# Causal score tiles: narrower mask matmuls, query tiles 1 and 2 issued together, and row maxima taken per tile

A Trainium2 kernel in raw Bass, reviewed for correctness before it was run.

## The reference

~~~python
import numpy as np
import jax
import jax.numpy as jnp
def _softmax(x, axis=-1):
    return jax.nn.softmax(x, axis=axis)
def _gelu(x):
    return jax.nn.gelu(x, approximate=True)
def _silu(x):
    return jax.nn.silu(x)
def _sigmoid(x):
    return jax.nn.sigmoid(x)
def _layernorm(x, axis=-1, eps=1e-05):
    m = jnp.mean(x, axis=axis, keepdims=True)
    v = jnp.var(x, axis=axis, keepdims=True)
    return (x - m) / jnp.sqrt(v + eps)
def _scatter_add(tgt, idx, src, axis=0):
    return tgt.at[idx].add(src)
def _segment_sum(src, seg, n):
    return jax.ops.segment_sum(src, seg, n)
kernel_name = 'mk_prb_d1_jaxref_r4_178328'
def setup_inputs(seed: int=0):
    np.random.seed(seed)
    _w = jnp.asarray
    def _L0_attn_setup():
        import jax, jax.numpy as jnp
        import numpy as np
        B, T, C = (64, 64, 256)
        N_HEAD, HEAD_SIZE, KV_RANK = (16, 64, 128)
        BLOCK_SIZE = 64
        key = jax.random.key(seed)
        ks = jax.random.split(key, 5)
        HD = N_HEAD * HEAD_SIZE
        def init(k, shape):
            fan_in = shape[0]
            bound = 1.0 / np.sqrt(fan_in)
            return jax.random.uniform(k, shape, jnp.float32, -bound, bound)
        return {'x': jax.random.normal(ks[0], (B, T, C), jnp.float32), 'w_kv_down': init(ks[1], (C, KV_RANK)), 'w_kv_up': init(ks[2], (KV_RANK, 2 * HD)), 'w_q': init(ks[3], (C, HD)), 'w_out': init(ks[4], (HD, C))}
    _L0_attn_in = _L0_attn_setup()
    def _L0_ffn_setup():
        import jax, jax.numpy as jnp
        import numpy as np
        H = 256
        I = 128
        E = 8
        K = 2
        SI = I * 2
        B, S = (2, 256)
        def _mlp(x, gw, uw, dw):
            return jax.nn.silu(x @ gw.T) * (x @ uw.T) @ dw.T
        key = jax.random.key(seed)
        ks = jax.random.split(key, 9)
        s = 0.02
        return {'x': jax.random.normal(ks[0], (B, S, H), jnp.float32), 'gate_w': jax.random.normal(ks[1], (E, H), jnp.float32) * s, 'lb_bias': jnp.zeros((E,), jnp.float32), 'expert_gate_w': jax.random.normal(ks[2], (E, I, H), jnp.float32) * s, 'expert_up_w': jax.random.normal(ks[3], (E, I, H), jnp.float32) * s, 'expert_down_w': jax.random.normal(ks[4], (E, H, I), jnp.float32) * s, 'shared_gate_w': jax.random.normal(ks[5], (SI, H), jnp.float32) * s, 'shared_up_w': jax.random.normal(ks[6], (SI, H), jnp.float32) * s, 'shared_down_w': jax.random.normal(ks[7], (H, SI), jnp.float32) * s}
    _L0_ffn_in = _L0_ffn_setup()
    _d = {'L0_attn_x': _L0_attn_in['x'], 'L0_attn_w_kv_down': _L0_attn_in['w_kv_down'], 'L0_attn_w_kv_up': _L0_attn_in['w_kv_up'], 'L0_attn_w_q': _L0_attn_in['w_q'], 'L0_attn_w_out': _L0_attn_in['w_out'], 'L0_ffn_gate_w': _L0_ffn_in['gate_w'], 'L0_ffn_lb_bias': _L0_ffn_in['lb_bias'], 'L0_ffn_expert_gate_w': _L0_ffn_in['expert_gate_w'], 'L0_ffn_expert_up_w': _L0_ffn_in['expert_up_w'], 'L0_ffn_expert_down_w': _L0_ffn_in['expert_down_w'], 'L0_ffn_shared_gate_w': _L0_ffn_in['shared_gate_w'], 'L0_ffn_shared_up_w': _L0_ffn_in['shared_up_w'], 'L0_ffn_shared_down_w': _L0_ffn_in['shared_down_w']}
    _x0 = _d['L0_attn_x']
    _d['L0_attn_x'] = jax.random.normal(jax.random.fold_in(jax.random.key(seed), 1), (8, 512, 256), dtype=_x0.dtype)
    del _x0
    return _d
def reference(L0_attn_x, L0_attn_w_kv_down, L0_attn_w_kv_up, L0_attn_w_q, L0_attn_w_out, L0_ffn_gate_w, L0_ffn_lb_bias, L0_ffn_expert_gate_w, L0_ffn_expert_up_w, L0_ffn_expert_down_w, L0_ffn_shared_gate_w, L0_ffn_shared_up_w, L0_ffn_shared_down_w):
    def _L0_attn_ref(x, w_kv_down, w_kv_up, w_q, w_out):
        import jax, jax.numpy as jnp
        import numpy as np
        B, T, C = (64, 64, 256)
        N_HEAD, HEAD_SIZE, KV_RANK = (16, 64, 128)
        BLOCK_SIZE = 64
        Bx, Tx, Cx = x.shape
        HD = N_HEAD * HEAD_SIZE
        latent_kv = x @ w_kv_down
        kv = latent_kv @ w_kv_up
        k, v = (kv[..., :HD], kv[..., HD:])
        k = k.reshape(Bx, Tx, N_HEAD, HEAD_SIZE)
        v = v.reshape(Bx, Tx, N_HEAD, HEAD_SIZE)
        q = (x @ w_q).reshape(Bx, Tx, N_HEAD, HEAD_SIZE)
        scale = HEAD_SIZE ** (-0.5)
        att = jnp.einsum('bqhd,bkhd->bhqk', q, k) * scale
        causal = jnp.tril(jnp.ones((Tx, Tx), dtype=bool))
        att = jnp.where(causal, att, -jnp.inf)
        att = jax.nn.softmax(att, axis=-1)
        y = jnp.einsum('bhqk,bkhd->bqhd', att, v)
        y = y.reshape(Bx, Tx, HD)
        return y @ w_out
    def _L0_ffn_ref(x, gate_w, lb_bias, expert_gate_w, expert_up_w, expert_down_w, shared_gate_w, shared_up_w, shared_down_w):
        import jax, jax.numpy as jnp
        import numpy as np
        H = 256
        I = 128
        E = 8
        K = 2
        SI = I * 2
        B, S = (2, 256)
        def _mlp(x, gw, uw, dw):
            return jax.nn.silu(x @ gw.T) * (x @ uw.T) @ dw.T
        b, s, h = x.shape
        xf = x.reshape(-1, h)
        logits = xf @ gate_w.T + lb_bias
        scores = jax.nn.sigmoid(logits.astype(jnp.float32))
        topw, topi = jax.lax.top_k(scores, K)
        topw = (topw / (topw.sum(-1, keepdims=True) + 1e-08)).astype(x.dtype)
        out = jnp.zeros_like(xf)
        for e in range(E):
            m = topi == e
            sel = m.any(axis=-1)
            cnt = m.sum()
            wmean = (topw * m).sum() / jnp.maximum(cnt, 1).astype(topw.dtype)
            y = _mlp(xf, expert_gate_w[e], expert_up_w[e], expert_down_w[e])
            out = out + jnp.where(sel[:, None], y * wmean, jnp.zeros((), x.dtype))
        out = out.reshape(b, s, h)
        out = out + _mlp(x, shared_gate_w, shared_up_w, shared_down_w)
        return out
    x = L0_attn_x
    xn = _layernorm(x, axis=-1)
    x = x + _L0_attn_ref(xn, L0_attn_w_kv_down, L0_attn_w_kv_up, L0_attn_w_q, L0_attn_w_out) + _L0_ffn_ref(xn, L0_ffn_gate_w, L0_ffn_lb_bias, L0_ffn_expert_gate_w, L0_ffn_expert_up_w, L0_ffn_expert_down_w, L0_ffn_shared_gate_w, L0_ffn_shared_up_w, L0_ffn_shared_down_w)
    return x
_drawn_inputs = setup_inputs
def setup_inputs(seed=0):
    import zlib
    import numpy as np
    out = dict(_drawn_inputs(seed))
    spreads = {'L0_ffn_lb_bias': (0.0, 0.8)}
    factors = {'L0_attn_w_q': 32.606,
     'L0_ffn_gate_w': 7.838,
     'L0_ffn_expert_gate_w': 6.781,
     'L0_ffn_expert_up_w': 6.696,
     'L0_ffn_expert_down_w': 6.707,
     'L0_ffn_shared_gate_w': 3.38,
     'L0_ffn_shared_up_w': 3.345,
     'L0_ffn_shared_down_w': 3.349,
     'L0_attn_w_kv_down': 4.183,
     'L0_attn_w_kv_up': 3.732,
     'L0_attn_w_out': 3.748}
    for name, (base, spread) in spreads.items():
        noise = np.random.default_rng([zlib.crc32(name.encode()), seed]).standard_normal(out[name].shape)
        drawn = base * np.exp(spread * noise) if base else spread * noise
        out[name] = jnp.asarray(drawn.astype(out[name].dtype))
    for name, factor in factors.items():
        out[name] = (out[name] * factor).astype(out[name].dtype)
    return out
~~~

## The kernel before

This version passed the check below.

Parts that the change does not touch are left out, as marked.

~~~python
from contextlib import ExitStack
import concourse.bass as bass
from concourse import mybir
F32 = mybir.dt.float32
F32R = mybir.dt.float32r
BF16 = mybir.dt.bfloat16
U32 = mybir.dt.uint32
ALU = mybir.AluOpType
ACT = mybir.ActivationFunctionType
AX = mybir.AxisListType
NBATCH = 8
T = 512
C = 256
NH = 16
NE = 8
NW = NE + 2
EPS = 1e-5
MB = 512
NBLK = 23
TOKENS = NBATCH * T
NHT = NBATCH * NH
PT_AT = [0, 512, 1152, 1024]
PT_Z = 896
PT_W = 1408
P_AT = [0, 128, 384, 768]
SPLIT_ORDER = [NE, NE + 1] + list(range(NE))
ROUTE_SUMS = 23
ROUTE_GAP = 12
ROUTE_OPS = 60
LAG = {"exp": 2, "pt": 3, "ya": 2, "y": 5, "yh": 7, "yl": 8, "q": 2, "k": 1, "v": 3, "sg": 2, "h": 0, "hh": 4, "hl":
       8, "bt": 2, "rr": 3, "rb": 9, "max": 0, "pth": 0, "yb": 1}
AT = {"query": (0.3, 1.3), "key": (2.3, 2.6), "value": (1.7, 3.0), "out_part": (4.0, 1.3), "stats": -3.7, "scale":
      -2.9, "rows": -1.3, "first": 53.0, "last": 177.0, "split": 0.9, "shared0": 19.0}
HELD = {"scores": 3, "transposes": 4, "attend": 4, "query": 3, "key": 4, "value": 3, "gate_up": 4, "out_part": 1,
        "down": 2, "recip_rows": 1, "block_rows": 4}
TAKERS = ("norm_rows", "gate_logits", "gate_columns", "latent", "query", "key", "value", "out_part", "gate_up", "down",
# ... lines 37 to 45 left out
def work_order():
# ... lines 47 to 84 left out
    for i in range(3):
        at(17.5, "ring_load", i)
    first_block, last_block = AT["first"], AT["last"]
    plan = [((32 * b + 9) if b else AT["shared0"], [("s", b, 0), ("s", b, 1)]) for b in range(NBATCH)]
    plan += [(first_block + j * (last_block - first_block) / (NBLK - 1), [("r", j)]) for j in range(NBLK)]
    plan.sort(key=lambda x: x[0])
    now = 0
    for start, group in plan:
        k0 = len(items)
        groups.append((k0, len(group)))
        for item in group:
            now = max(now + 2.5, start)
            k = len(items)
            items.append(item + (len(groups) - 1,))
# ... lines 99 to 111 left out
    for b in range(NBATCH):
        own = b >= 5
        if not own:
            at(32 * b + 38, "store", b)
        f = max(fix_at, 32 * b + 34) if own else fix_at
        f = min(f, 2 * NHT + 4)
        fix_at = f + 8
        at(f, "rows_load", b)
        if not own:
            at(f, "aside_load", b)
        at(max(f + 4, 32 * b + 38 if own else 0), "combine", b)
    put("norm_stats", 0)
    put("split_w", "d")
# ... lines 125 to 130 left out
    def place(u, end):
# ... lines 132 to 139 left out
        if u < 0:
            tick(3)
    for P in range(min(fill) // 4, max(fill) // 4 + 1):
        end = P > NHT // 2
        if 0 <= P < NHT // 2:
            put("recip", P)
        if 0 <= P + 1 < NHT // 2:
            for j in range(2):
                put("scores", P + 1, j)
                tick()
        place(4 * P, end)
        for h in range(2):
            n = 2 * P - 1 + h
            if h:
                if 0 <= P + 1 < NHT // 2:
                    put("scores", P + 1, 2)
                    tick()
                place(4 * P + 2, end)
# ... lines 158 to 160 left out
            if 0 <= P < NHT // 2:
                for j in range(3):
                    put("transposes", n + 1, j)
                    tick()
                if not h:
                    put("recip_rows", P)
                    tick()
# ... lines 168 to 182 left out
def attention_moe_kernel(nc, x, w_q, w_kvd, w_kvu, w_out, gate_w, lb_bias, w_moe, consts, out):
    ctx = ExitStack()
    with ctx:
        def sb(name, shape, dt=F32):
            return ctx.enter_context(nc.sbuf_tensor(name, shape, dt))
        def new_sem(name):
            return ctx.enter_context(nc.semaphore("s_" + name))
        wqH = sb("wqH", [128, 2, 1024], F32R)
        wqL = sb("wqL", [128, 2, 1024], F32R)
        wkH = sb("wkH", [128, 1024], F32R)
        wkL = sb("wkL", [128, 1024], F32R)
        wvH = sb("wvH", [128, 1024], F32R)
        wvL = sb("wvL", [128, 1024], F32R)
        wdH = sb("wdH", [128, 2, 128], F32R)
        wdL = sb("wdL", [128, 2, 128], F32R)
        woH = sb("woH", [128, 8, 256], F32R)
        woL = sb("woL", [128, 8, 256], F32R)
        wr = sb("wr", [128, 3, 2, 768], F32R)
        xs = sb("xs", [128, 2, 2, 512], F32R)
        xg = sb("xg", [128, 2, 2, 512], F32R)
        lat = sb("lat", [128, 2, 512], F32R)
        vv = sb("vv", [128, 2, 4, 4, 128], F32R)
        qk = sb("qk", [128, 2, 2, 2, 512], F32R)
        pp = sb("pp", [128, 4, 1280])
        ptH = sb("ptH", [128, PT_W], F32R)
        ptL = sb("ptL", [128, PT_W], F32R)
        rb = sb("rb", [128, 512])
        yf = sb("yf", [128, 512])
        yy = sb("yy", [128, 2, 2, 512], F32R)
        acc = sb("acc", [128, 3, 4, 256])
        xr = sb("xr", [128, 4, 256])
        hf = sb("hf", [128, 2, 512])
        hh = sb("hh", [128, 3, 2, 512], F32R)
        ident = sb("ident", [128, 128])
        identb = sb("identb", [128, 2, 128], BF16)
        maskb = sb("maskb", [128, 2, 256], BF16)
        gw = sb("gw", [128, 2, 8])
        gwH = sb("gwH", [128, 2, 8], F32R)
        gwL = sb("gwL", [128, 2, 8], F32R)
        lb = sb("lb", [128, 8])
        ones = sb("ones", [128, 128])
        st = sb("st", [128, 4, 6])
        mv = sb("mv", [128, 4, 2])
        ve = sb("ve", [128, 4])
        half = sb("half", [128, 4])
        rstd = sb("rstd", [128, 4])
        nmax = sb("nmax", [128, 4, 4])
        rs = sb("rs", [128, 4, 8])
        rr = sb("rr", [128, 4, 8])
        rrT = sb("rrT", [8, 2, 128])
        lg = sb("lg", [128, 32, 8])
        kc = sb("kc", [128, 136])
        m1 = sb("m1", [128, 32])
        m2 = sb("m2", [128, 32])
        m3 = sb("m3", [128, 32])
        e1 = sb("e1", [128, 8])
        wm = sb("wm", [128, 8])
        PS = [ctx.enter_context(nc.psum_tensor(f"PS{i}", [128, 512], F32)) for i in range(8)]
        xs_d = nc.dram_tensor("xs_scratch", [NBATCH, 128, 2048], F32)
        wm_d = nc.dram_tensor("wm_scratch", [NW * 128, 1536], F32)
        xn_d = nc.dram_tensor("xn_scratch", [TOKENS, C], F32)
        id_d = nc.dram_tensor("id_scratch", [NBLK * MB, 1], F32)
        y_d = nc.dram_tensor("y_scratch", [NBLK * MB, C], F32)
        rr_d = nc.dram_tensor("rr_scratch", [4, 2, 4, 128], F32)
        part_d = nc.dram_tensor("part_scratch", [TOKENS, C], F32)
# ... lines 248 to 265 left out
        p_xt, p_lgt, p_lgc, p_tot, p_idt, p_lat, p_q, p_k, p_v = (
            new_sem("p_" + n) for n in ("xt", "lgt", "lgc", "tot", "idt", "lat", "q", "k", "v"))
        p_S, p_T, p_rb, p_PV, p_out, p_bt, p_gu, p_dn = (
            new_sem("p_" + n) for n in ("S", "T", "rb", "PV", "out", "bt", "gu", "dn"))
        a_whi, a_xth, a_lgr, a_sig, a_lat, a_q, a_k, a_v, a_exp, a_pt, a_rb, a_yb, a_yh, a_wo = (
            new_sem("a_" + n) for n in ("whi", "xth", "lgr", "sig", "lat", "q", "k", "v", "exp", "pt", "rb", "yb", "yh",
                                        "wo"))
        a_wm, a_bt, a_tanh, a_hh, a_ys = (new_sem("a_" + n) for n in ("wm", "bt", "tanh", "hh", "ys"))
        v_cst, v_wlo, v_st, v_mv, v_xn, v_xtl, v_lg, v_ro, v_tot, v_tokens, v_lat, v_q, v_k, v_v = (
            new_sem("v_" + n) for n in ("cst", "wlo", "st", "mv", "xn", "xtl", "lg", "ro", "tot", "tokens", "lat", "q",
                                        "k", "v"))
        v_max, v_pt, v_rr, v_ya, v_bt, v_sg, v_h, v_add, v_fx = (
            new_sem("v_" + n) for n in ("max", "pt", "rr", "ya", "bt", "sg", "h", "add", "fx"))
        g_cst, g_ve, g_rstd, g_xn, g_wm, g_wo, g_y, g_yl, g_hl = (
            new_sem("g_" + n) for n in ("cst", "ve", "rstd", "xn", "wm", "wo", "y", "yl", "hl"))
# ... lines 281 to 303 left out
        def last_add(b):
            return max(fixed[b, 0], fixed[b, 1])
        def split_done(i):
            q = SPLIT_ORDER.index(i)
# ... lines 308 to 310 left out
        released_by = {
            "scores": lambda P, jh: (a_exp, 8 * P + (2, 4, 5, 6, 7, 8)[jh]),
            "transposes": lambda n, j: (v_pt, 3 * n + j + 1),
            "norm_rows": lambda b, c: (v_xtl, 2 * b + c + 1),
# ... lines 315 to 332 left out
        for at_tick, t in enumerate(ticks):
            for piece in t:
                if piece[0] == "totals":
                    takers = [("totals", 0, 0), ("totals", 1, 0)]
                elif piece[0] == "scores":
                    takers = [("scores", piece[1], 2 * piece[2]), ("scores", piece[1], 2 * piece[2] + 1)]
                elif piece[0] in released_by:
                    takers = [(tuple(piece) + (0, 0))[:3]]
# ... lines 341 to 347 left out
        def bank(*piece):
            return bank_of[piece]
        def released(*piece):
            before = before_of[piece]
            if not before:
                return g_cst, 1
            return released_by[before[0]](*before[1:])
# ... lines 355 to 372 left out
        ROUTE = ["s", "w", "c0", "c1", "A", "tot", "pos", "tri"]
# ... lines 374 to 392 left out
        def out_w(c):
            s = slice(c * 1024, c * 1024 + 1024)
            return (w_out[:, s],) + tuple(a[:, :, :].rearrange("p c n -> p (c n)")[:, s] for a in (woH, woL))
        def rows128(d):
            return d.rearrange("(t p) c -> p t c", p=128)
        def tile2(g):
            return g[:, :].rearrange("p (t n) -> p t n", t=2)
        def S_tiles(j):
            return (0, 1) if j == 0 else (j + 1,)
        def exps(n, t):
            P, h = divmod(n, 2)
            return 8 * P + (1 + 2 * h, 2 + 2 * h, 5 + h, 7 + h)[t]
        def f32(a):
            return a.bitcast(F32)
        def sync_program(e):
            w = Waits(e)
            e.dma_start(x_in(0), rows128(x[0])).then_inc(d_xin[0], 16)
            e.dma_start(ident[:, :], consts[:, 0:128]).then_inc(d_ident, 16)
            e.dma_start(hf[:, 0, 0:384], consts[:, 0:384]).then_inc(d_mask, 16)
            e.dma_start(hf[0:64, 1, 0:384], consts[64:128, 0:384]).then_inc(d_mask, 16)
            e.dma_start(hf[64:128, 1, 0:384], consts[0:64, 0:384]).then_inc(d_mask, 16)
            e.dma_start(gw[:, :, :], gate_w).then_inc(d_gw, 16)
            e.dma_start(lb[:, :], lb_bias).then_inc(d_lb, 16)
# ... lines 416 to 518 left out
                        e.dma_start(rows128(out[i]), acc[:, 2, :, :]).then_inc(d_fstore, 16)
                    else:
                        e.dma_start(rows128(out[i]), acc[:, i % 2, :, :]).then_inc(d_store[i % 2], 16)
                elif kind == "w_out" and lag == 0:
                    if i:
                        w.wait_ge(g_wo, 1)
                    else:
                        w.wait_ge(v_wlo, whi_at["k"])
                    e.dma_start(acc[:, 0, :, :].rearrange("p t n -> p (t n)"), out_w(i)[0]).then_inc(d_wout, 16)
            w.wait_ge(d_fstore, 16 * 5)
            w.wait_ge(d_store[0], 16 * 4)
            w.wait_ge(d_store[1], 16 * 4)
        def tensor_program(e):
            w = Waits(e)
            def three(o, pairs, first=True, last=True):
                for i, (aH, aL, bH, bL) in enumerate(pairs):
                    e.matmul(o, aH, bH, start=first and i == 0, stop=False)
                    e.matmul(o, aH, bL, start=False, stop=False)
                    done = e.matmul(o, aL, bH, start=False, stop=last and i == len(pairs) - 1)
                return done
            for lag, kind, i, j in walk():
                if lag:
                    continue
                if kind in released_by and kind not in ("totals", "scores"):
                    g = bank(kind, i, j)
                    free = released(kind, i, j)
                if kind == "scores":
                    w.wait_ge(v_q, i + 1)
                    w.wait_ge(v_k, i + 1)
                    w.wait_ge(v_cst, 4)
                    banks = [bank(kind, i, 2 * j + h) for h in range(2)]
                    for h in range(2):
                        w.wait_ge(*released(kind, i, 2 * j + h))
                    kH, qH = qk[:, i % 2, 0, 0, :], qk[:, i % 2, 0, 1, :]
                    kL, qL = qk[:, i % 2, 1, 0, :], qk[:, i % 2, 1, 1, :]
                    for t in S_tiles(j):
                        n = max(256, 128 * (t + 1))
                        at = 256 if t == 1 else 0
                        q = slice(128 * t, 128 * t + 128)
                        for a, m, first in ((qH, kH, True), (qH, kL, False), (qL, kH, False)):
                            for h in range(2):
                                r = slice(64 * h, 64 * h + 64)
                                e.matmul(banks[h][:, at:at + n], a[r, q], m[r, 0:n], start=first, stop=False)
                        m0, mn = (at, 256) if t == 0 else (at + 128 * t, 128)
                        for u in range(2):
                            for h in range(2):
                                r = slice(64 * h, 64 * h + 64)
                                done = e.matmul(banks[h][:, m0:m0 + mn], identb[r, u, :], maskb[r, u, 0:mn], start=False,
                                                stop=u == 1)
                                if u == 1 and t == S_tiles(j)[-1]:
                                    done.then_inc(p_S, 1)
                elif kind == "transposes":
                    w.wait_ge(*free)
                    for kt, q0, at in ([(j, j, 0)] if j < 2 else [(3, 3, 0), (2, 2, 128)]):
                        for t in range(q0, 4):
                            w.wait_ge(a_exp, exps(i, t))
                            o = g[:, at + 128 * (t - q0):at + 128 * (t - q0) + 128]
                            done = e.transpose(o, pp[:, i % 4, P_AT[t] + 128 * kt:P_AT[t] + 128 * kt + 128], ident[:, :])
                    done.then_inc(p_T, 1)
                elif kind == "attend":
                    Gr = i // 4
                    w.wait_ge(v_v, 2 * Gr + 2)
                    w.wait_ge(v_pt, 3 * i + 1)
                    w.wait_ge(*free)
                    for kt in range(4):
                        w.wait_ge(v_pt, 3 * i + min(kt, 2) + 1)
                        q0, at, n = ((0, 0, 512), (128, 512, 384), (256, 1152, 256), (256, 896, 256))[kt]
                        for m in (ptH, ptL):
                            done = e.matmul(g[:, q0:q0 + n], vv[:, Gr % 2, kt, i % 4, :], m[:, at:at + n],
                                            start=kt == 0 and m is ptH, stop=kt == 3 and m is ptL)
                    done.then_inc(p_PV, 1)
                elif kind == "recip_rows":
                    w.wait_ge(v_rr, i + 1)
                    w.wait_ge(*free)
                    e.transpose(g[0:8, 0:128], rr[:, i % 4, :], ident[:, :]).then_inc(p_rb, 1)
                elif kind == "query":
                    b, p = divmod(i, 8)
                    s = slice(p * 128, p * 128 + 128)
                    w.wait_ge(*xs_ready(b))
                    w.wait_ge(v_wlo, whi_at["q1"])
# ... lines 599 to 601 left out
                elif kind == "key":
                    b, p = divmod(i, 8)
                    s = slice(p * 128, p * 128 + 128)
                    w.wait_ge(v_lat, b + 1)
                    w.wait_ge(v_wlo, whi_at["k"])
                    w.wait_ge(*free)
                    three(g[:, :], [(wkH[:, s], wkL[:, s], lat[:, 0, :], lat[:, 1, :])]).then_inc(p_k, 1)
                elif kind == "value":
                    b, g4 = divmod(i, 4)
                    s = slice(g4 * 256, g4 * 256 + 256)
                    w.wait_ge(v_lat, b + 1)
                    w.wait_ge(v_wlo, whi_at["v"])
                    w.wait_ge(*free)
                    for n in range(2):
                        t = slice((2 * j + n) * 128, (2 * j + n) * 128 + 128)
                        done = three(g[:, n * 256:n * 256 + 256], [(lat[:, 0, t], lat[:, 1, t], wvH[:, s], wvL[:, s])])
                    done.then_inc(p_v, 1)
                elif kind == "latent":
                    w.wait_ge(*xs_ready(i))
# ... lines 621 to 624 left out
                elif kind == "out_part":
# ... lines 626 to 629 left out
                    for n in range(2):
                        t = slice((2 * j + n) * 128, (2 * j + n) * 128 + 128)
                        done = three(g[:, 256 * n:256 * n + 256],
                                     [(yy[:, p, 0, t], yy[:, p, 1, t], woH[:, 2 * g4 + p, :], woL[:, 2 * g4 + p, :])
                                      for p in range(2)])
                    done.then_inc(p_out, 1)
                elif kind == "norm_rows":
                    w.wait_ge(*scaled(i))
                    w.wait_ge(d_ident, 16)
                    w.wait_ge(*free)
                    for t in range(4):
                        done = e.transpose(g[:, t * 128:t * 128 + 128], x_in(i)[:, t, j * 128:j * 128 + 128], ident[:, :])
                    done.then_inc(p_xt, 1)
                elif kind == "gate_logits":
                    w.wait_ge(v_xtl, 2 * i + 2)
                    w.wait_ge(v_cst, 2)
                    w.wait_ge(*free)
                    three(g[0:8, :], [(gwH[:, c, :], gwL[:, c, :]) + xT_part(i, c) for c in range(2)]).then_inc(p_lgt, 1)
                elif kind == "gate_columns":
                    w.wait_ge(a_lgr, i + 1)
                    w.wait_ge(*free)
                    for t in range(4):
                        done = e.transpose(g[:, 8 * t:8 * t + 8], hf[0:8, 1, 128 * t:128 * t + 128], ident[0:8, 0:8])
                    done.then_inc(p_lgc, 1)
                elif kind == "totals":
                    g, g2 = bank("totals", 0, 0), bank("totals", 1, 0)
                    w.wait_ge(v_ro, ROUTE_SUMS)
                    w.wait_ge(g_cst, 1)
                    w.wait_ge(d_tri, 16)
                    w.wait_ge(*released("totals", 0, 0))
                    w.wait_ge(*released("totals", 1, 0))
                    e.matmul(g[:, 0:256], ones[:, :], rv("A"), start=True, stop=True)
                    e.matmul(g[:, 256:512], rv("tri", 128), rv("A"), start=True, stop=True).then_inc(p_tot, 1)
                    e.matmul(g2[:, 0:8], ones[:, :], e1[:, :], start=True, stop=True).then_inc(p_tot, 1)
                elif kind == "tokens_columns":
                    w.wait_ge(d_idl, 16)
# ... lines 666 to 668 left out
                elif kind == "block_rows":
                    w.wait_ge(d_xr, 64 * i + 64)
                    w.wait_ge(*free)
                    for t in range(4):
                        done = e.transpose(g[:, t * 128:t * 128 + 128], xr[:, t, j * 128:j * 128 + 128], ident[:, :])
                    done.then_inc(p_bt, 1)
                elif kind == "gate_up":
                    item = items[i]
# ... lines 677 to 688 left out
                elif kind == "down":
# ... lines 690 to 692 left out
                    for n in range(2):
                        t = slice((2 * j + n) * 128, (2 * j + n) * 128 + 128)
                        done = three(g[:, 256 * n:256 * n + 256],
                                     [(hh[:, k % 3, 0, t], hh[:, k % 3, 1, t], wr[:, k % 3, 0, 512:768],
                                       wr[:, k % 3, 1, 512:768]) for k in range(k0, k0 + n_items)])
                    done.then_inc(p_dn, 1)
        def scalar_program(e):
            w = Waits(e)
            def copy(o, i):
                return e.activation(o, i, ACT.Copy)
            for lag, kind, i, j in walk():
# ... lines 704 to 722 left out
                elif kind == "gate_logits" and lag == 0:
                    w.wait_ge(p_lgt, i + 1)
                    if i:
                        w.wait_ge(p_lgc, i)
                    copy(hf[0:8, 1, :], bank(kind, i, j)[0:8, :]).then_inc(a_lgr, 1)
                elif kind == "routing" and lag == 0:
                    w.wait_ge(v_lg, NBATCH)
# ... lines 730 to 732 left out
                    e.activation(rv("s"), lgf, ACT.Exp, scale=-1.0).then_inc(a_sig, 1)
                elif kind == "latent" and lag == 0:
                    w.wait_ge(p_lat, i + 1)
                    if i:
                        w.wait_ge(p_k, 8 * i)
                        w.wait_ge(p_v, 8 * i)
                    copy(lat[:, 0, :], bank(kind, i, j)[:, :]).then_inc(a_lat, 1)
                elif kind == "query" and lag == 0:
                    w.wait_ge(p_q, i + 1)
                    if i >= 2:
                        w.wait_ge(p_S, 6 * (i - 1))
                    copy(qk[:, i % 2, 0, 1, :], bank(kind, i, j)[:, :]).then_inc(a_q, 1)
                elif kind == "key" and lag == 0:
                    w.wait_ge(p_k, i + 1)
                    if i >= 2:
                        w.wait_ge(p_S, 6 * (i - 1))
                    e.activation(qk[:, i % 2, 0, 0, :], bank(kind, i, j)[:, :], ACT.Copy, scale=0.125).then_inc(a_k, 1)
                elif kind == "value" and lag == 0:
                    w.wait_ge(p_v, 2 * i + j + 1)
                    if i >= 2:
                        w.wait_ge(p_PV, 4 * (i - 2) + 4)
                    copy(vv[:, i % 2, 2 * j:2 * j + 2, :, 0:64],
                         bank(kind, i, j)[:, :].rearrange("p (t h n) -> p t h n", t=2, h=4)).then_inc(a_v, 1)
                elif kind == "scores" and lag == LAG["exp"]:
                    for h in range(2):
                        g = bank(kind, i, 2 * j + h)
                        w.wait_ge(v_max, 6 * i + 2 * j + h + 1)
                        for t in S_tiles(j):
                            n = 128 * (t + 1)
                            at = 256 if t == 1 else 0
                            b = 2 * (i % 2) + h
                            if i >= 2:
                                w.wait_ge(p_T, 3 * (2 * (i - 2) + h) + min(t, 2) + 1)
                            else:
                                w.wait_ge(v_wlo, whi_at["q1"])
                            if i >= 4:
                                w.wait_ge(v_rr, i - 3)
                            e.activation(pp[:, b, P_AT[t]:P_AT[t] + n], g[:, at:at + n], ACT.Exp,
                                         bias=nmax[:, b, t:t + 1],
                                         accum_out=rs[:, i % 4, 2 * t + h:2 * t + h + 1]).then_inc(a_exp, 1)
                elif kind == "transposes" and lag == LAG["pth"]:
                    at, n = ((0, 512), (512, 384), (1024, 384))[j]
                    w.wait_ge(p_T, 3 * i + j + 1)
                    if i:
                        w.wait_ge(p_PV, i)
                    else:
                        w.wait_ge(g_cst, 4)
                    copy(ptH[:, at:at + n], bank(kind, i, j)[:, 0:n]).then_inc(a_pt, 1)
                elif kind == "recip_rows" and lag == 0:
                    w.wait_ge(p_rb, i + 1)
                    if i >= 2:
                        w.wait_ge(d_rr, 16 * i - 16)
                    copy(rrT[:, i % 2, :], bank(kind, i, j)[0:8, 0:128]).then_inc(a_rb, 1)
                elif kind == "attend" and lag == LAG["yb"]:
                    P, h = divmod(i, 2)
                    w.wait_ge(p_PV, i + 1)
                    if P:
                        w.wait_ge(g_yl, P)
                    copy(yf[64 * h:64 * h + 64, :], bank(kind, i, j)[64:128, :]).then_inc(a_yb, 1)
                elif kind == "attend" and lag == LAG["yh"] and i % 2:
                    P = i // 2
# ... lines 794 to 802 left out
                elif kind == "gate_up" and lag == 0 and j == 0:
# ... lines 804 to 806 left out
                    else:
                        w.wait_ge(p_lgc, NBATCH)
                    e.activation(hf[:, i % 2, :], bank(kind, i, j)[:, :], ACT.Tanh, scale=0.5).then_inc(a_tanh, 1)
                elif kind == "gate_up" and lag == LAG["hh"] and j == 1:
                    w.wait_ge(v_h, i + 1)
                    if i >= 3:
                        w.wait_ge(p_dn, down_done(i - 3))
                    else:
                        w.wait_ge(d_wmd[0], 16 * (NW // 2))
                        w.wait_ge(d_wmd[1], 16 * (NW // 2))
                    copy(hh[:, i % 3, 0, :], hf[:, i % 2, :]).then_inc(a_hh, 1)
                elif kind == "down" and lag == 0 and items[groups[i][0]][0] == "r":
                    b = items[groups[i][0]][1]
# ... lines 820 to 825 left out
        def route_ops(e, w):
# ... lines 827 to 840 left out
            def reduce(o, a, op):
                own()
                e.tensor_reduce(o, a, AX.X, op).then_inc(v_ro, 1)
            def recip(o):
                own()
# ... lines 846 to 861 left out
            yield
            reduce(m1[:, :], rv3("s"), ALU.max)
            yield
            for k, m in enumerate((m1, m2)):
                if k:
                    own()
                    e.scalar_tensor_tensor(rv("s"), rv("c0"), -4.0, rv("s"), ALU.mult, ALU.add).then_inc(v_ro, 1)
                    yield
                    reduce(m2[:, :], rv3("s"), ALU.max)
                    yield
                tt(rv3(f"c{k}"), rv3("s"), bm(m), ALU.is_equal)
                yield
                tt(rv3(f"c{k}"), rv3(f"c{k}"), bt(rank), ALU.mult)
                yield
                reduce(m3[:, :], rv3(f"c{k}"), ALU.max)
                yield
                tt(rv3(f"c{k}"), rv3(f"c{k}"), bm(m3), ALU.is_equal)
# ... lines 879 to 912 left out
            n_tok = rv(a_)[:, 248:256]
            ts(e1[:, :], n_tok, 1.0, None, ALU.max)
            yield
            recip(e1[:, :])
# ... lines 917 to 945 left out
                yield
            tb = rv("tot", 8 * NBLK).rearrange("p (a b) -> p a b", b=8)
            be = rv("A", NBLK)
            tt(tb, upto.unsqueeze(1).to_broadcast([128, NBLK, 8]), jc.unsqueeze(2).to_broadcast([128, NBLK, 8]), ALU.is_le)
            yield
            reduce(be, tb, ALU.add)
            yield
            ts(be, be, float(NE - 1), 128.0, ALU.min, ALU.mult)
            yield
            own()
            e.tensor_scalar(be, be, pcol, None, ALU.add).then_inc(v_ro, 1)
            yield
            cp(row_of, be)
            assert count[0] == ROUTE_OPS, count[0]
            yield
        def vector_program(e):
            w = Waits(e)
            route = route_ops(e, w)
            def low(o, a, hi):
                return e.tensor_tensor(o, a, f32(hi), ALU.subtract)
            w.wait_ge(d_gw, 16)
            e.tensor_copy(gwH[:, :, :], gw[:, :, :]).then_inc(v_cst, 1)
            w.wait_ge(v_cst, 1)
            low(gwL[:, :, :], gw[:, :, :], gwH[:, :, :]).then_inc(v_cst, 1)
            w.wait_ge(d_mask, 48)
            e.tensor_copy(identb[:, :, :], hf[:, :, 0:128]).then_inc(v_cst, 1)
            e.tensor_copy(maskb[:, :, :], hf[:, :, 128:384]).then_inc(v_cst, 1)
            for lag, kind, i, j in walk():
                if kind == "norm_stats" and lag == 0:
                    a = x_in(i)
                    w.wait_ge(d_xin[i % 2], 16 * (i // 2 + 1))
                    if i:
                        w.wait_ge(v_mv, 4 * i)
                    for t in range(4):
                        e.bn_stats(st[:, t, :], a[:, t, :]).then_inc(v_st, 1)
                    if i:
                        w.wait_ge(*scaled(i - 1))
                        w.wait_ge(g_ve, i)
                    for t in range(4):
                        w.wait_ge(v_st, 4 * i + t + 1)
                        e.bn_aggr(mv[:, t, :], st[:, t, :]).then_inc(v_mv, 1)
                elif kind == "norm_scale" and lag == 0 and i == 0:
                    a = x_in(i)
                    w.wait_ge(g_rstd, i + 1)
                    for t in range(4):
                        e.tensor_scalar(a[:, t, :], a[:, t, :], mv[:, t, 0:1], rstd[:, t:t + 1], ALU.subtract,
                                        ALU.mult).then_inc(v_xn, 1)
                elif kind == "split_w" and lag == 0:
                    raw, _, oH, oL = raw_w[i]
                    w.wait_ge(a_whi, whi_at[i])
                    low(oL, raw, oH).then_inc(v_wlo, 1)
                elif kind == "norm_rows" and lag == 1:
                    oH, oL = xT_part(i, j)
# ... lines 999 to 1017 left out
                elif kind == "tokens_columns" and lag == 0:
                    w.wait_ge(p_idt, 1)
                    w.wait_ge(v_ro, ROUTE_OPS)
                    e.tensor_copy(token_of, bank(kind, i, j)[:, 0:4 * NBLK]).then_inc(v_tokens, 1)
                elif kind == "latent" and lag == 1:
                    w.wait_ge(a_lat, i + 1)
                    low(lat[:, 1, :], bank(kind, i, j)[:, :], lat[:, 0, :]).then_inc(v_lat, 1)
                elif kind == "query" and lag == LAG["q"]:
                    w.wait_ge(a_q, i + 1)
                    low(qk[:, i % 2, 1, 1, :], bank(kind, i, j)[:, :], qk[:, i % 2, 0, 1, :]).then_inc(v_q, 1)
                elif kind == "key" and lag == LAG["k"]:
                    w.wait_ge(a_k, i + 1)
                    e.scalar_tensor_tensor(qk[:, i % 2, 1, 0, :], bank(kind, i, j)[:, :], 0.125, f32(qk[:, i % 2, 0, 0, :]),
                                           ALU.mult, ALU.subtract).then_inc(v_k, 1)
                elif kind == "value" and lag == LAG["v"]:
                    w.wait_ge(a_v, 2 * i + j + 1)
                    low(vv[:, i % 2, 2 * j:2 * j + 2, :, 64:128],
                        bank(kind, i, j)[:, :].rearrange("p (t h n) -> p t h n", t=2, h=4),
                        vv[:, i % 2, 2 * j:2 * j + 2, :, 0:64]).then_inc(v_v, 1)
                elif kind == "scores" and lag == LAG["max"]:
                    for h in range(2):
                        g = bank(kind, i, 2 * j + h)
                        b = 2 * (i % 2) + h
                        if i >= 2:
                            w.wait_ge(a_exp, exps(2 * (i - 2) + h, S_tiles(j)[-1]))
                        w.wait_ge(p_S, 6 * i + 2 * j + h + 1)
                        if j == 0:
                            e.tensor_reduce(nmax[:, b, 0:2], g[:, :].rearrange("p (t k) -> p t k", t=2), AX.X, ALU.max,
                                            negate=True).then_inc(v_max, 1)
                        else:
                            e.tensor_reduce(nmax[:, b, j + 1:j + 2], g[:, 0:128 * (j + 2)], AX.X, ALU.max,
                                            negate=True).then_inc(v_max, 1)
                elif kind == "transposes" and lag == LAG["pt"]:
                    at, n = ((0, 512), (512, 384), (1024, 384))[j]
                    w.wait_ge(a_pt, 3 * i + j + 1)
                    low(ptL[:, at:at + n], bank(kind, i, j)[:, 0:n], ptH[:, at:at + n]).then_inc(v_pt, 1)
                elif kind == "recip" and lag == 0:
                    w.wait_ge(a_exp, 8 * i + 8)
                    if i >= 4:
                        w.wait_ge(p_rb, i - 3)
                    e.reciprocal(rr[:, i % 4, :], rs[:, i % 4, :]).then_inc(v_rr, 1)
                elif kind == "attend" and lag == LAG["ya"]:
                    s = slice(64 * (i % 2), 64 * (i % 2) + 64)
                    w.wait_ge(a_yb, i + 1)
                    e.tensor_tensor(yf[s, :], bank(kind, i, j)[0:64, :], yf[s, :], ALU.add).then_inc(v_ya, 1)
                elif kind == "out_part" and lag == 0:
                    b = i // 4
                    a = acc[:, b % 2, 2 * j:2 * j + 2, :]
                    w.wait_ge(p_out, 2 * i + j + 1)
                    w.wait_ge(d_acc[b % 2], 16 * (b // 2 + 1))
                    w.wait_ge(v_add, added[kind, i, j] - 1)
                    e.tensor_tensor(a, a, tile2(bank(kind, i, j)), ALU.add).then_inc(v_add, 1)
                elif kind == "down" and lag == 0 and items[groups[i][0]][0] == "s":
                    b = items[groups[i][0]][1]
                    a = acc[:, b % 2, 2 * j:2 * j + 2, :]
                    w.wait_ge(p_dn, 2 * i + j + 1)
                    w.wait_ge(d_acc[b % 2], 16 * (b // 2 + 1))
# ... lines 1075 to 1079 left out
                elif kind == "gate_up" and lag == LAG["sg"] and j == 0:
                    t = hf[:, i % 2, :]
                    w.wait_ge(a_tanh, i + 1)
                    e.scalar_tensor_tensor(t, t, 1.0, bank(kind, i, j)[:, :], ALU.add, ALU.mult).then_inc(v_sg, 1)
                elif kind == "gate_up" and lag == LAG["h"] and j == 1:
                    t = hf[:, i % 2, :]
                    w.wait_ge(p_gu, 2 * i + 2)
                    w.wait_ge(v_sg, i + 1)
# ... lines 1088 to 1106 left out
        def gpsimd_program(e):
# ... lines 1108 to 1112 left out
            for lag, kind, i, j in walk():
# ... lines 1114 to 1177 left out
                elif kind == "gate_up" and lag == LAG["hl"] and j == 1:
# ... lines 1179 to 1181 left out
                    else:
                        w.wait_ge(d_wmd[0], 16 * (NW // 2))
                        w.wait_ge(d_wmd[1], 16 * (NW // 2))
                    e.tensor_tensor(hh[:, i % 3, 1, :], hf[:, i % 2, :], f32(hh[:, i % 3, 0, :]),
                                    ALU.subtract).then_inc(g_hl, 1)
                elif kind == "attend" and lag == LAG["y"] and i % 2:
                    P = i // 2
# ... lines 1189 to 1191 left out
                elif kind == "attend" and lag == LAG["yl"] and i % 2:
                    P = i // 2
# ... lines 1194 to 1212 left out
def kernel(**inputs):
# ... lines 1214 to 1236 left out
    arrays = {
# ... lines 1238 to 1243 left out
        "lb_bias": np.tile(a["L0_ffn_lb_bias"][None, :], (128, 1)),
# ... lines 1245 to 1247 left out
    arrays = {f"in_{k}": np.ascontiguousarray(v) for k, v in arrays.items()}
    nc = bacc.Bacc("TRN2", target_bir_lowering=False, num_devices=1)
    args = [nc.dram_tensor(k, v.shape, mybir.dt.from_np(v.dtype), kind="ExternalInput").ap() for k, v in arrays.items()]
    args.append(nc.dram_tensor("out_0", (NBATCH, T, C), F32, kind="ExternalOutput").ap())
# ... lines 1252 to 1255 left out
~~~

## The change

The change cuts TensorE work in the scores step. The causal mask becomes 128 columns wide, the half that serves query rows 64 to 127 is added only to the columns it can affect, and tiles 1 and 2 are issued as one run so that their mask matmuls sit together. Tile 0 no longer needs its unused upper 128 columns masked, because VectorE now takes one maximum per query tile over exactly the columns that the exponential reads. ScalarE then waits on a per-tile count of `v_max`, so each exponential can start as soon as its own maximum is ready.

~~~diff
--- before.py
+++ after.py
@@ -214,9 +214,9 @@
         hf = sb("hf", [128, 2, 512])
         hh = sb("hh", [128, 3, 2, 512], F32R)
         ident = sb("ident", [128, 128])
         identb = sb("identb", [128, 2, 128], BF16)
-        maskb = sb("maskb", [128, 2, 256], BF16)
+        maskb = sb("maskb", [128, 2, 128], BF16)
         gw = sb("gw", [128, 2, 8])
         gwH = sb("gwH", [128, 2, 8], F32R)
         gwL = sb("gwL", [128, 2, 8], F32R)
         lb = sb("lb", [128, 8])
@@ -541,33 +541,38 @@
                     continue
                 if kind in released_by and kind not in ("totals", "scores"):
                     g = bank(kind, i, j)
                     free = released(kind, i, j)
-                if kind == "scores":
+                if kind == "scores" and j == 1:
+                    pass
+                elif kind == "scores":
                     w.wait_ge(v_q, i + 1)
                     w.wait_ge(v_k, i + 1)
                     w.wait_ge(v_cst, 4)
-                    banks = [bank(kind, i, 2 * j + h) for h in range(2)]
-                    for h in range(2):
-                        w.wait_ge(*released(kind, i, 2 * j + h))
                     kH, qH = qk[:, i % 2, 0, 0, :], qk[:, i % 2, 0, 1, :]
                     kL, qL = qk[:, i % 2, 1, 0, :], qk[:, i % 2, 1, 1, :]
-                    for t in S_tiles(j):
-                        n = max(256, 128 * (t + 1))
-                        at = 256 if t == 1 else 0
-                        q = slice(128 * t, 128 * t + 128)
-                        for a, m, first in ((qH, kH, True), (qH, kL, False), (qL, kH, False)):
+                    runs = (((0, 0, 256, 0),), ((1, 256, 256, 0), (2, 0, 384, 1))) if j == 0 else (((3, 0, 512, 2),),)
+                    for run in runs:
+                        for t, at, n, jj in run:
+                            q = slice(128 * t, 128 * t + 128)
                             for h in range(2):
-                                r = slice(64 * h, 64 * h + 64)
-                                e.matmul(banks[h][:, at:at + n], a[r, q], m[r, 0:n], start=first, stop=False)
-                        m0, mn = (at, 256) if t == 0 else (at + 128 * t, 128)
-                        for u in range(2):
-                            for h in range(2):
-                                r = slice(64 * h, 64 * h + 64)
-                                done = e.matmul(banks[h][:, m0:m0 + mn], identb[r, u, :], maskb[r, u, 0:mn], start=False,
-                                                stop=u == 1)
-                                if u == 1 and t == S_tiles(j)[-1]:
-                                    done.then_inc(p_S, 1)
+                                w.wait_ge(*released(kind, i, 2 * jj + h))
+                            for a, m, first in ((qH, kH, True), (qH, kL, False), (qL, kH, False)):
+                                for h in range(2):
+                                    r = slice(64 * h, 64 * h + 64)
+                                    e.matmul(bank(kind, i, 2 * jj + h)[:, at:at + n], a[r, q], m[r, 0:n], start=first,
+                                             stop=False)
+                        for t, at, n, jj in run:
+                            m0 = at + 128 * t
+                            for first in (True, False):
+                                for h in range(2):
+                                    r = slice(64 * h, 64 * h + 64)
+                                    c = 0 if first else 64
+                                    u = h if first else 1 - h
+                                    done = e.matmul(bank(kind, i, 2 * jj + h)[:, m0 + c:m0 + 128], identb[r, u, :],
+                                                    maskb[r, u, c:128], start=False, stop=not first)
+                                    if t and not first:
+                                        done.then_inc(p_S, 1)
                 elif kind == "transposes":
                     w.wait_ge(*free)
                     for kt, q0, at in ([(j, j, 0)] if j < 2 else [(3, 3, 0), (2, 2, 128)]):
                         for t in range(q0, 4):
@@ -755,13 +760,13 @@
                          bank(kind, i, j)[:, :].rearrange("p (t h n) -> p t h n", t=2, h=4)).then_inc(a_v, 1)
                 elif kind == "scores" and lag == LAG["exp"]:
                     for h in range(2):
                         g = bank(kind, i, 2 * j + h)
-                        w.wait_ge(v_max, 6 * i + 2 * j + h + 1)
                         for t in S_tiles(j):
                             n = 128 * (t + 1)
                             at = 256 if t == 1 else 0
                             b = 2 * (i % 2) + h
+                            w.wait_ge(v_max, exps(2 * i + h, t))
                             if i >= 2:
                                 w.wait_ge(p_T, 3 * (2 * (i - 2) + h) + min(t, 2) + 1)
                             else:
                                 w.wait_ge(v_wlo, whi_at["q1"])
@@ -968,9 +973,9 @@
             w.wait_ge(v_cst, 1)
             low(gwL[:, :, :], gw[:, :, :], gwH[:, :, :]).then_inc(v_cst, 1)
             w.wait_ge(d_mask, 48)
             e.tensor_copy(identb[:, :, :], hf[:, :, 0:128]).then_inc(v_cst, 1)
-            e.tensor_copy(maskb[:, :, :], hf[:, :, 128:384]).then_inc(v_cst, 1)
+            e.tensor_copy(maskb[:, :, :], hf[:, :, 128:256]).then_inc(v_cst, 1)
             for lag, kind, i, j in walk():
                 if kind == "norm_stats" and lag == 0:
                     a = x_in(i)
                     w.wait_ge(d_xin[i % 2], 16 * (i // 2 + 1))
@@ -1040,13 +1045,11 @@
                         b = 2 * (i % 2) + h
                         if i >= 2:
                             w.wait_ge(a_exp, exps(2 * (i - 2) + h, S_tiles(j)[-1]))
                         w.wait_ge(p_S, 6 * i + 2 * j + h + 1)
-                        if j == 0:
-                            e.tensor_reduce(nmax[:, b, 0:2], g[:, :].rearrange("p (t k) -> p t k", t=2), AX.X, ALU.max,
-                                            negate=True).then_inc(v_max, 1)
-                        else:
-                            e.tensor_reduce(nmax[:, b, j + 1:j + 2], g[:, 0:128 * (j + 2)], AX.X, ALU.max,
+                        for t in S_tiles(j):
+                            at = 256 if t == 1 else 0
+                            e.tensor_reduce(nmax[:, b, t:t + 1], g[:, at:at + 128 * (t + 1)], AX.X, ALU.max,
                                             negate=True).then_inc(v_max, 1)
                 elif kind == "transposes" and lag == LAG["pt"]:
                     at, n = ((0, 512), (512, 384), (1024, 384))[j]
                     w.wait_ge(a_pt, 3 * i + j + 1)
~~~

## The check

The check is the build for the chip, then a run in the instruction-level simulator with its race detector on. The run must end, and the outputs must be finite and agree with the reference within bounds. The ways it can end:

A. it passes
B. a data race: two accesses to the same memory (SBUF, PSUM or DRAM) that nothing orders, a PSUM bank conflict among them
C. a semaphore race: a wait that different increments can meet, or an increment or clear that is not ordered with a wait and can change what the wait sees
D. deadlock or hang: instructions wait on each other for ever, whether the build finds the cycle, the simulator stops, or the run times out
E. NaN or inf turns up in an output or on the way
F. wrong values: finite, but they differ from the reference by more than the check allows
G. a read of memory that was never written or still holds another tile's data, or an access out of bounds
H. the build refuses the kernel: no space, an operand or instruction that the hardware rules do not allow, or a check of the builder such as low-precision accumulation
I. the chip stops the program with an error

## The review, before the run

**Mask arithmetic: safe.** `hf[:, 1]` holds the constants with their 64-row halves swapped. With `u = h if first else 1 - h`, the first matmul uses mask rows 0–63 for both heads and the second uses rows 64–127. A row q ≥ 64 masks only keys k > q, so columns `c:128` with `c = 64` are enough. For tile 0, columns 128–255 stay unmasked. The reduce takes `g[:, 0:128]` and the exponential reads `n = 128`, so nobody reads them.

**Written-bits: safe.** Tile 0 shares a bank with tile 1, and tile 1's `start` clears that bank's bits. Tile 0 with its mask is a separate earlier run, so it is complete by then. Tile 2's start is in another bank, so tile 1's late mask still accumulates. Head h always uses row group h and its own bank, so two row tiles do not share a bank.

**`p_S`: safe.** Increments come from t = 1 (h0, h1), t = 2 (h0, h1) and t = 3 (h0, h1). That is six per pair, in the order `6 * i + 2 * j + h + 1` expects. The `qk` reuse wait `6 * (i - 1)` still covers every reader.

**`v_max` count: safe.** There are now eight increments per pair. The order is h0t0, h0t1, h1t0, h1t1, then t2 and t3 for each head. That equals `exps` = 8P + (1+2h, 2+2h, 5+h, 7+h). Reuse of `nmax` waits on `a_exp` for the last tile of the piece two pairs back.

**Deadlock: unlikely.** PE now waits for tile 2's banks before it posts `p_S` for j = 0. VectorE blocks on that `p_S` at lag 0. A cycle needs a bank whose previous user is released after that maximum. Shortly before scores there are usually three transposes, preceded by an attend, so at most about four banks are likely busy. The other four were taken earlier and, with lags of at most 3, are released before this tick. The allocator lines are not shown, so some risk remains.

**Shapes and dtypes: safe.** `maskb` and its copy from `hf[:, :, 128:256]` are both [128, 2, 128]. The reduces have the form of the old else branch.

**Least trusted: the j = 0 bank between VectorE and ScalarE.** Previously one `tensor_reduce` read the whole bank. Every exponential of that bank waited for it through `w.wait_ge(v_max, 6 * i + 2 * j + h + 1)`.

Now VectorE issues two reduces on one bank: `g[:, 0:128]`, which posts 8P+1+2h, and `g[:, 256:512]`, which posts 8P+2+2h. ScalarE's tile 0 exponential waits only for `exps(2 * i + h, 0)` = 8P+1+2h. For pair 0, head 0, it may start at `v_max` = 1, while the reduce that will post 2 is still reading the same bank on the same 128 partitions. The columns are disjoint but the bank is one.

No other wait closes this gap. The `p_T` and `v_rr` waits concern older pairs, and `v_wlo` concerns weights. The lag of 2 is only emission order. In the prologue ScalarE probably has little else to do, so real overlap is likely too.

The Trainium skill's PSUM page says two engines must not access one bank and quadrant at once, ScalarE read against VectorE read included. It adds that the chip reports a collision and the colliding reads mostly return wrong data. In the visible code of the earlier version, every ScalarE/VectorE pair of readers on a bank is ordered (`a_lat`, `a_q`, `a_k`, `a_v`, `a_pt`, `a_yb`, `a_tanh`, whole-bank `v_max`). This is the first unordered pair. If the detector counts only pairs with a write, the version passes. Waiting on the bank's last tile, `exps(2 * i + h, S_tiles(j)[-1])`, would order the pair.

Bank release stays sound: `a_exp` 8P+2 and 8P+4 follow the tile 1 exponential, which waits for the second reduce.

Chances: A 0.38, B 0.50, C 0.02, D 0.05, E 0.01, F 0.02, G 0.01, H 0.01, I 0.00.

Forecast: B

## The result

The version failed with a data race.

~~~text
PsumBankConflict: PSUM bank conflict (core 0): Activation READ(PS6) and the earlier DVE READ(PS6) both use PSUM bank 6, partitions 0-31, and nothing orders them: the earlier instruction is DVE instruction #29 and engine Activation is only synchronized with DVE instructions through #28. Two engines may not access one 2048-byte PSUM bank within the same 32-partition quadrant at the same time, reads included and whether or not their bytes overlap (here partitions 0-127 on DVE and 0-127 on Activation): the bank is one single-ported RAM per partition and the hardware does not arbitrate. On trn2 the NEFF runs to completion and NRT reports TRAINIUM_NC_ERROR_TYPE_PSUM_COLLISION (NRT_EXEC_COMPLETED_WITH_ERR, code 1004), a colliding read can return corrupted data and a colliding Activation or DVE write is mostly dropped; measured for every pairing of a PE write, an Activation read or write and a DVE read or write in one block, clean across quadrants and across banks. Order the two with a semaphore wait, or put them on different banks. (neuron-cc's scheduler fences such pairs, in a pass concourse does not run; Tile serializes the accesses to each PSUM bank.)
Prior Instruction I-4340 : DVE TensorReduce out=[dt.float32@nmax_set+1:[[16, 128], [1, 1]]] in=[dt.float32@PS6_set+256:[[512, 128], [1, 256]]] op=AluOpType.max axis=AxisListType.X negate=True  update:S[s_v_max]++1
Current Instruction I-778 : ACT Activation wait:S[s_v_wlo]>=3 out=[dt.float32@pp_set:[[5120, 128], [1, 128]], dt.float32@rs_set:[[32, 128], [1, 1]]] in=[dt.float32@PS6_set:[[512, 128], [1, 128]], dt.float32@nmax_set:[[16, 128], [1, 1]], 1, 0] func=ActivationFunctionType.Exp  update:S[s_a_exp]++1
~~~

## The repair

A later version passed the same check. Against the failing version:

~~~diff
--- before.py
+++ after.py
@@ -759,19 +759,19 @@
                     copy(vv[:, i % 2, 2 * j:2 * j + 2, :, 0:64],
                          bank(kind, i, j)[:, :].rearrange("p (t h n) -> p t h n", t=2, h=4)).then_inc(a_v, 1)
                 elif kind == "scores" and lag == LAG["exp"]:
                     for h in range(2):
                         g = bank(kind, i, 2 * j + h)
                         for t in S_tiles(j):
                             n = 128 * (t + 1)
                             at = 256 if t == 1 else 0
                             b = 2 * (i % 2) + h
-                            w.wait_ge(v_max, exps(2 * i + h, t))
+                            w.wait_ge(v_max, exps(2 * i + h, max(t, 1)))
                             if i >= 2:
                                 w.wait_ge(p_T, 3 * (2 * (i - 2) + h) + min(t, 2) + 1)
                             else:
                                 w.wait_ge(v_wlo, whi_at["q1"])
                             if i >= 4:
                                 w.wait_ge(v_rr, i - 3)
                             e.activation(pp[:, b, P_AT[t]:P_AT[t] + n], g[:, at:at + n], ACT.Exp,
                                          bias=nmax[:, b, t:t + 1],
                                          accum_out=rs[:, i % 4, 2 * t + h:2 * t + h + 1]).then_inc(a_exp, 1)
~~~

## Why

**The fault.** Tiles 0 and 1 of one head share a PSUM bank. `S_tiles(0)` is `(0, 1)`, and `at = 256 if t == 1 else 0` places them at columns 0 and 256 of the same `g`.

Before the change, one `tensor_reduce` read the whole bank and posted one `v_max`. Both exponentials of that bank waited for it through `w.wait_ge(v_max, 6 * i + 2 * j + h + 1)`.

The change split that reduce into two instructions on one bank. It also moved ScalarE's wait inside the tile loop as `w.wait_ge(v_max, exps(2 * i + h, t))`. With `exps` giving `8 * P + 1 + 2 * h` for tile 0 and `8 * P + 2 + 2 * h` for tile 1, the tile 0 exponential no longer waits for the tile 1 reduce.

**The two instructions.** The ScalarE instruction writes `pp_set` at offset 0 and `rs_set` at offset 0, and reads `PS6_set` columns 0–127. The `rs` offset gives `i % 4 == 0`, t = 0 and h = 0. The wait `S[s_v_wlo]>=3` comes from the `else` of `if i >= 2`. So this is pair 0, head 0, tile 0.

The VectorE instruction writes `nmax_set+1`, which is b = 0 and t = 1, and reads `PS6_set+256` for 256 columns. It is the tile 1 reduce of head 0.

**The order of events.**
1. VectorE runs the tile 0 reduce, and `v_max` becomes 1.
2. VectorE goes on to the tile 1 reduce in the same bank, which will post 2.
3. ScalarE's `v_max` wait is for `exps(0, 0)` = 1, so, with its `v_wlo` wait met, it may start its exponential now.

The tool says the same: ScalarE is synchronized with VectorE only through #28, while the tile 1 reduce is #29. In the code, the tile 0 reduce of that head stands directly before it. The other waits ahead of this exponential concern weights (`v_wlo`) or older pairs (`p_T`, `v_rr`).

**The repair.** One expression changes: `exps(2 * i + h, max(t, 1))`. For tile 0 the wait becomes `8 * P + 2 + 2 * h`, the count that the tile 1 reduce posts. Both reduces of the bank are then complete before either exponential reads it. For t = 1, 2 and 3 the value is unchanged. Tiles 2 and 3 have a bank per head to themselves, with one reduce each, so they never had the problem.

This is a cure: the missing order between two engines is now a semaphore wait ahead of the instruction that conflicted. The cost is that tile 0's exponential loses its head start over the tile 1 reduce.

**What is not to blame.** The passing version differs from the failing one in this line alone. The 128-column mask, the 64-column second mask matmul, the joint issue of tiles 1 and 2, the `j == 1` `pass`, the new `p_S` placement and the per-tile reduces all remain.

**What is not settled.** The tool judges by missing order, so the message does not show whether the two reads would overlap in time. By the same arithmetic, the `v_max` wait of head 1 leaves the same gap (counts 3 and 4 for pair 0), and so does that of every later pair. The message reports one conflict, so whether some other wait orders those reads is not shown. Giving tile 0 a bank of its own, the tool's other suggestion, is also not run.

## On a chip

It could do harm on a chip: the Trainium skill's PSUM page reports that overlapping ScalarE and VectorE reads of one bank and quadrant raised `PSUM_COLLISION` in every measured execute, disjoint columns included, and that colliding reads mostly return wrong data. The code lets the exponential start just as the tile 1 reduce begins, so overlap is plausible, but no chip run of this kernel is shown.

## The review in hindsight

The review forecast B and named the pair that the tool reported: the tile 0 exponential against the second reduce of the same bank, starting with "pair 0, head 0".

The deciding step was to compare the wait count with the count posted by the last reader of the bank, 8P+1+2h against 8P+2+2h. It then checked that `p_T`, `v_rr` and `v_wlo` do not close the gap. The order it proposed, `exps(2 * i + h, S_tiles(j)[-1])`, gives the same values as the repair's `max(t, 1)` for every tile.

It left 0.38 on a pass and named one condition for it, that "the detector counts only pairs with a write". The page it had just cited says that reads against reads collide on the chip, and way B of the check names a PSUM bank conflict. Both speak against that condition, but neither states the detector's rule, so some doubt was fair.

Its remarks on overlap in the prologue were not needed. The tool objected to the missing order, and timing did not enter the message.

Its open worry about a deadlock over banks is answered by the repaired version, which keeps that issue order and passed.

## What to carry to other kernels

When one instruction that read a whole PSUM bank is split into several, check every wait that relied on it. A finer count may release another engine while a later part is still reading the same bank.

Order ScalarE and VectorE by bank and 32-partition quadrant, and count two reads of disjoint columns as a conflict. For each bank, compare the waiter's number with the number posted by the last instruction of the other engine that is meant to touch the bank before the waiter, and not only with that of the instruction that produces the waiter's operand.
